# A change to a kernel

A Trainium2 kernel in raw Bass. Each change is traced through the code before it is run; then its result is given, and at the end why.

## The inputs

From the reference program:

~~~python
kernel_name = 'mk_conv_preact_d1_conv_nchw512_r2_c320a2'
_drawn_inputs = setup_inputs
def setup_inputs(seed: int=0):
    np.random.seed(seed)
    _w = jnp.asarray
    def _rec_inputs():
        import jax
        import jax.numpy as jnp
        _gk = jax.random.key(seed)
        x = -9.26e-05 + 0.9999 * jax.random.normal(jax.random.fold_in(_gk, 1), (32, 256, 48, 48), jnp.float32)
        return x
    x = _rec_inputs()
    def _L0_conv_setup():
        import jax, jax.numpy as jnp
        import numpy as np
        K = 3
        M = 4
        key = jax.random.key(seed)
        ks = jax.random.split(key, 10)
        N, C, H, W = (32, 256, 48, 48)
        Cm = C // M
        P = 256
        sc = 0.05
        x = jax.random.normal(ks[0], (N, C, H, W), jnp.float32)
        Wc = jax.random.normal(ks[1], (Cm, C), jnp.float32) * sc
        bc = jax.random.normal(ks[2], (Cm,), jnp.float32) * sc
        Wkk = jax.random.normal(ks[3], (K * K,), jnp.float32) * sc
        bkk = jax.random.normal(ks[4], (K * K,), jnp.float32) * sc
        Wck = jax.random.normal(ks[5], (Cm, 2), jnp.float32) * sc
        bck = jax.random.normal(ks[6], (Cm,), jnp.float32) * sc
        b_ad = jax.random.normal(ks[7], (Cm,), jnp.float32) * sc
        Wf = jax.random.normal(ks[8], (P, Cm), jnp.float32) * sc
        bf = jax.random.normal(ks[9], (P,), jnp.float32) * sc
        return {'x': x, 'Wc': Wc, 'bc': bc, 'Wkk': Wkk, 'bkk': bkk, 'Wck': Wck, 'bck': bck, 'b_ad': b_ad, 'Wf': Wf, 'bf': bf}
    _L0_conv_all = _L0_conv_setup()
    _L0_conv_in = {k: v for k, v in _L0_conv_all.items() if k in ('Wc', 'bc', 'Wkk', 'bkk', 'Wck', 'bck', 'b_ad', 'Wf', 'bf')}
    del _L0_conv_all
    return {'x': x, 'L0_conv_Wc': _L0_conv_in['Wc'], 'L0_conv_bc': _L0_conv_in['bc'], 'L0_conv_Wkk': _L0_conv_in['Wkk'], 'L0_conv_bkk': _L0_conv_in['bkk'], 'L0_conv_Wck': _L0_conv_in['Wck'], 'L0_conv_bck': _L0_conv_in['bck'], 'L0_conv_b_ad': _L0_conv_in['b_ad'], 'L0_conv_Wf': _L0_conv_in['Wf'], 'L0_conv_bf': _L0_conv_in['bf']}
def setup_inputs(seed=0):
    import zlib
    import numpy as np
    out = dict(_drawn_inputs(seed))
    spreads = {}
    factors = {'L0_conv_bc': 4.168,
     'L0_conv_Wkk': 64.0,
     'L0_conv_bkk': 8.0,
     'L0_conv_b_ad': 8.0,
     'L0_conv_bf': 4.329}
    for name, (base, spread) in spreads.items():
        noise = np.random.default_rng([zlib.crc32(name.encode()), seed]).standard_normal(out[name].shape)
        drawn = base * np.exp(spread * noise) if base else spread * noise
        out[name] = jnp.asarray(drawn.astype(out[name].dtype))
    for name, factor in factors.items():
        out[name] = (out[name] * factor).astype(out[name].dtype)
    return out
~~~

## The kernel

This version passes the check below.

~~~python
from contextlib import ExitStack
import numpy as np
import concourse.bass as bass
import concourse.mybir as mybir
from concourse.alu_op_type import AluOpType as ALU
ACT = mybir.ActivationFunctionType
F32 = mybir.dt.float32
F16 = mybir.dt.float16
BF16 = mybir.dt.bfloat16
I32 = mybir.dt.int32
AX = mybir.AxisListType
P = 128
HALVES = 2
SIDE = 48
PIX = SIDE * SIDE
C = P * HALVES
CM = 64
K = 3
TAPS = K * K
TERMS = 3
BLOCK = SIDE // K
GROUP = 8
EPS = 1e-5
HROWS = SIDE // 2
HPIX = HROWS * SIDE
CHUNKS = 3
CROWS = HROWS // CHUNKS
CPIX = CROWS * SIDE
MAIN_ROWS = 10
MAIN = MAIN_ROWS * SIDE
REST_ROWS = HROWS - 2 * MAIN_ROWS
REST = REST_ROWS * SIDE
LEFT = 2
PITCH = LEFT + SIDE + 2
RING = 8
AHEAD = 5
FIRST, PAST = -3, 2
MEAN, NEG = TAPS, TAPS + 1
FEATS = TAPS + 2
XN_BOUND = 136.0
F16_SAFE = 30000.0
EXPONENT_BITS = 0x7F800000
BANK = 512
CONV_BANKS = (0, 1)
F_BANK = 2
STATS_BANK = 7
OUT_UNITS = ((0, 0, 5), (0, 1, 3), (0, 2, 5), (1, 0, 3), (1, 2, 5), (1, 1, 3))
AIDED = (1, 3)
DIRECT = (0, 2, 4, 5)
PIECES = ((0, MAIN, 0, MAIN), (MAIN, MAIN, HPIX, MAIN), (2 * MAIN, REST, 2 * MAIN, HPIX))
def count(images, add, per=1):
    return images * per + add
def wait(eng, sem, images, add=0, per=1):
    value = count(images, add, per)
    if not isinstance(value, int) or value > 0:
        eng.wait_ge(sem, value)
CONST_COLS = {
    "wc_t": HALVES * P,
    "wf_t": HALVES * P,
    "bc": 1,
    "b_ad": 1,
    "bf": HALVES,
    "kk": 2 * TAPS,
    "ck": 3 * CM,
    "bc_row": CM,
    "group_avg": P,
    "group_var": P,
    "ones": P,
}
def build(nc, x, consts, out):
    N = x.shape[0]
    assert N % 2 == 0 and N >= 2 * RING + AHEAD
    ctx = ExitStack()
    with ctx:
        def sb(name, shape, dt=F32):
            return ctx.enter_context(nc.sbuf_tensor(name, shape, dt))
        def sem(name):
            return ctx.enter_context(nc.semaphore(name))
        const = sb("const", [P, sum(CONST_COLS.values())])
        first = dict(zip(CONST_COLS, np.cumsum([0, *CONST_COLS.values()]).tolist()))
        def part(name):
            return const[:, first[name]:first[name] + CONST_COLS[name]]
        bcs, bads, bfs, bcr = (part(name) for name in ("bc", "b_ad", "bf", "bc_row"))
        gavg, gvar, ones = (part(name) for name in ("group_avg", "group_var", "ones"))
        wct = part("wc_t").rearrange("p (t o) -> p t o", t=HALVES)
        wft = part("wf_t").rearrange("p (t o) -> p t o", t=HALVES)
        kk = part("kk").rearrange("p (k l) -> p k l", k=2)
        ck = part("ck").rearrange("p (k o) -> p k o", k=3)
        out_bias = sb("out_bias", [P, HALVES])
        bnd = sb("bnd", [P, 16])
        wc_abs = sb("wc_abs", [P, HALVES, CM])
        bc_abs = sb("bc_abs", [P, CM])
        f_bound = sb("f_bound", [P, CM])
        X = sb("X", [P, RING, HALVES, PIX])
        lone = sb("lone", [P, HALVES, 2 * MAIN])
        unused = sb("unused", [P, HALVES, PIX], BF16)
        feats = sb("feats", [P, 2, HALVES, FEATS])
        proj_in = sb("proj_in", [P, 2, HALVES, FEATS])
        neg_mean = sb("neg_mean", [P, 2])
        sq = sb("sq", [P, 2, HALVES])
        norm = sb("norm", [P, 2, 5])
        wcn_t = sb("wcn_t", [P, 2, HALVES, P])
        pool_g = sb("pool_g", [P, 2, TAPS])
        mean_act = sb("mean_act", [P, 2, TAPS + 1])
        f_bias = sb("f_bias", [P, 2])
        dyn_a = sb("dyn_a", [P, TAPS, CM])
        dyn_b = sb("dyn_b", [P, TAPS, CM])
        dyn_hi = sb("dyn_hi", [P, 2, TAPS, CM], F16)
        dyn_lo = sb("dyn_lo", [P, 2, TAPS, CM], F16)
        f32 = sb("f32", [P, HROWS, SIDE])
        f_hi = sb("f_hi", [P, 2, HROWS + 2, PITCH], F16)
        f_lo = sb("f_lo", [P, 2, HROWS + 2, PITCH], F16)
        Y = sb("Y", [P, 2, HPIX])
        ps = ctx.enter_context(nc.psum_tensor("ps", [P, 8, BANK], F32))
        pst = ps[:, STATS_BANK, :]
        const_in = sem("const_in")
        pads_zero = sem("pads_zero")
        setup_dve = sem("setup_dve")
        bound_mm = sem("bound_mm")
        bias_mm = sem("bias_mm")
        weights_ready = sem("weights_ready")
        loaded = [[sem(f"loaded_{b}_{t}") for t in range(HALVES)] for b in range(RING)]
        stored = [[sem(f"stored_{b}_{t}") for t in range(HALVES)] for b in range(RING)]
        means = sem("means")
        maxima = sem("maxima")
        gmean_mm = sem("gmean_mm")
        neg_ready = sem("neg_ready")
        squares = sem("squares")
        gvar_mm = sem("gvar_mm")
        var_ready = sem("var_ready")
        feats_read = sem("feats_read")
        std_ready = sem("std_ready")
        norm_step = sem("norm_step")
        wcn_ready = sem("wcn_ready")
        proj_mm = sem("proj_mm")
        relu_ready = sem("relu_ready")
        fbias_ready = sem("fbias_ready")
        gains_ready = sem("gains_ready")
        dyn_step = sem("dyn_step")
        dyn_hi_ready = sem("dyn_hi_ready")
        dyn_lo_ready = sem("dyn_lo_ready")
        f_mm = sem("f_mm")
        f_evac = sem("f_evac")
        flo_ready = sem("flo_ready")
        halo_hi = sem("halo_hi")
        halo_lo = sem("halo_lo")
        conv_begun = sem("conv_begun")
        main_mm = sem("main_mm")
        rest_mm = sem("rest_mm")
        y_main = sem("y_main")
        y_rest = sem("y_rest")
        out_mm = sem("out_mm")
        result = sem("result")
        evacuated = sem("evacuated")
        added = sem("added")
        xd = x.rearrange("n (p t) f -> n p t f", t=HALVES)
        od = out.rearrange("n (p t) f -> n p t f", t=HALVES)
        DYN_STEPS, NORM_STEPS, UNITS = 4, 3, len(OUT_UNITS)
        def over_images(eng, step):
            def at(i, u, lap):
                def im(k):
                    turns, slot = divmod(u + k, RING)
                    return i + k, slot, lap + turns
                return im
            for i in range(FIRST, RING):
                step(at(i, i % RING, i // RING))
            laps = (N - AHEAD) // RING
            with eng.Fori(1, laps) as lap:
                for u in range(RING):
                    step(at(lap * RING + u, u, lap))
            for i in range(RING * laps, N + PAST):
                step(at(i, i % RING, i // RING))
        def inside(i):
            return not isinstance(i, int) or 0 <= i < N
        def wait_loaded(eng, u, lap, t):
            eng.wait_ge(loaded[u][t], (lap + 1) * 16)
        def wait_left(eng, image, k):
            if k in AIDED:
                wait(eng, evacuated, image, AIDED.index(k) + 1, len(AIDED))
            else:
                wait(eng, result, image, DIRECT.index(k) + 1, len(DIRECT))
        def unit_out(u, k):
            t, piece, _ = OUT_UNITS[k]
            _, width, at, apart = PIECES[piece]
            if apart == width:
                return X[:, u, t, at:at + 2 * width].rearrange("p (b f) -> p b f", b=2)
            return X[:, u, t, :].rearrange("p (b f) -> p b f", b=2)[:, :, at:at + width]
        def unit_psum(k):
            _, piece, bank = OUT_UNITS[k]
            return ps[:, bank:bank + 2, 0:PIECES[piece][1]]
        def unit_lone(k):
            t, piece, _ = OUT_UNITS[k]
            return lone[:, t, :].rearrange("p (b f) -> p b f", b=2)
        block = ctx.enter_context(nc.Block())
        @block.sync
        def _(sp):
            sp.dma_start(const[:], consts).then_inc(const_in, 16)
            for b in range(RING):
                for t in range(HALVES):
                    sp.dma_start(X[:, b, t, :], xd[b, :, t, :]).then_inc(loaded[b][t], 16)
            def step(im):
                new, slot, turns = im(AHEAD)
                prev, pu, _ = im(-1)
                for t in range(HALVES):
                    if inside(new) and not (isinstance(new, int) and new < RING):
                        sp.wait_ge(stored[slot][t], turns * 16)
                        sp.dma_start(X[:, slot, t, :], xd[new, :, t, :]).then_inc(loaded[slot][t], 16)
                for t in range(HALVES):
                    if inside(prev):
                        sp.wait_ge(result, count(prev, 2 * (t + 1), len(DIRECT)))
                        sp.wait_ge(added, count(prev, 2 * (t + 1), len(DIRECT)))
                        sp.dma_start(od[prev, :, t, :], X[:, pu, t, :]).then_inc(stored[pu][t], 16)
            over_images(sp, step)
            for b in range(RING):
                for t in range(HALVES):
                    sp.wait_ge(stored[b][t], 16 * len(range(b, N, RING)))
        @block.gpsimd
        def _(pool):
            nc.gpsimd.memset(feats[:], 0.0).then_inc(pads_zero, 1)
            nc.gpsimd.memset(f_hi[:], 0.0).then_inc(pads_zero, 1)
            nc.gpsimd.memset(f_lo[:], 0.0).then_inc(pads_zero, 1)
            pool.wait_ge(weights_ready, 1)
            def step(im):
                def add_x(k, image):
                    n, u, lap = image
                    if inside(n):
                        pool.wait_ge(evacuated, count(n, AIDED.index(k) + 1, len(AIDED)))
                        nc.gpsimd.tensor_tensor(unit_out(u, k), unit_out(u, k), unit_lone(k), ALU.add) \
                            .then_inc(added, 2)
                def weight_sums(image):
                    n, u, lap = image
                    if not inside(n):
                        return
                    pool.wait_ge(gains_ready, count(n, 1))
                    wait(pool, dyn_lo_ready, n)
                    w0 = ck[:, 0:1, :].to_broadcast([P, TAPS, CM])
                    w1 = ck[:, 1:2, :].to_broadcast([P, TAPS, CM])
                    b0 = ck[:, 2:3, :].to_broadcast([P, TAPS, CM])
                    g = pool_g[:, u % 2, :].unsqueeze(2).to_broadcast([P, TAPS, CM])
                    s = mean_act[:, u % 2, 0:TAPS].unsqueeze(2).to_broadcast([P, TAPS, CM])
                    nc.gpsimd.tensor_tensor(dyn_a[:], w0, g, ALU.mult).then_inc(dyn_step, 1)
                    nc.gpsimd.tensor_tensor(dyn_b[:], w1, s, ALU.mult).then_inc(dyn_step, 1)
                    pool.wait_ge(dyn_step, count(n, 2, DYN_STEPS))
                    nc.gpsimd.tensor_tensor(dyn_a[:], dyn_a[:], dyn_b[:], ALU.add).then_inc(dyn_step, 1)
                    pool.wait_ge(dyn_step, count(n, 3, DYN_STEPS))
                    nc.gpsimd.tensor_tensor(dyn_a[:], dyn_a[:], b0, ALU.add).then_inc(dyn_step, 1)
                def f_low(image):
                    n, u, lap = image
                    if inside(n):
                        pool.wait_ge(f_evac, count(n, 2, 2))
                        inner = (slice(None), u % 2, slice(1, 1 + HROWS), slice(LEFT, LEFT + SIDE))
                        nc.gpsimd.tensor_tensor(f_lo[inner], f32[:], f_hi[inner], ALU.subtract) \
                            .then_inc(flo_ready, 1)
                add_x(3, im(-2))
                weight_sums(im(1))
                add_x(1, im(-1))
                f_low(im(1))
            over_images(pool, step)
        @block.scalar
        def _(act):
            act.wait_ge(pads_zero, 1)
            def step(im):
                def unit(k, image):
                    n, u, lap = image
                    if inside(n):
                        t, _, _ = OUT_UNITS[k]
                        wait(act, added, n, 2 * AIDED.index(k) - 2, 2 * len(AIDED))
                        act.wait_ge(out_mm, count(n, k + 1, UNITS))
                        nc.scalar.activation(unit_lone(k), unit_psum(k), ACT.Identity,
                                             bias=out_bias[:, t:t + 1]).then_inc(evacuated, 1)
                def square_sum(t, image):
                    n, u, lap = image
                    if inside(n):
                        act.wait_ge(neg_ready, count(n, 1))
                        wait(act, squares, n, t - 1, HALVES)
                        nc.scalar.activation(unused[:, t], X[:, u, t, :], ACT.Square,
                                             bias=neg_mean[:, u % 2:u % 2 + 1],
                                             accum_out=sq[:, u % 2, t:t + 1]).then_inc(squares, 1)
                def channel_mean(t, image):
                    n, u, lap = image
                    if inside(n):
                        wait_loaded(act, u, lap, t)
                        wait(act, means, n, t - 1, HALVES)
                        wait(act, squares, n, t - 1, HALVES)
                        if t == 0:
                            wait(act, feats_read, n, -1)
                        nc.scalar.activation(unused[:, t], X[:, u, t, :], ACT.Identity, scale=1.0 / PIX,
                                             accum_out=feats[:, u % 2, t, MEAN:MEAN + 1]).then_inc(means, 1)
                def deviation(image):
                    n, u, lap = image
                    if inside(n):
                        act.wait_ge(var_ready, count(n, 1))
                        nc.scalar.activation(norm[:, u % 2, 1:2], norm[:, u % 2, 0:1], ACT.Sqrt) \
                            .then_inc(std_ready, 1)
                def f_out(image):
                    n, u, lap = image
                    if not inside(n):
                        return
                    act.wait_ge(fbias_ready, count(n, 1))
                    if isinstance(n, int) and n == 0:
                        act.wait_ge(pads_zero, 3)
                    act.wait_ge(f_mm, count(n, CHUNKS, CHUNKS))
                    src = ps[:, F_BANK:F_BANK + CHUNKS, 0:CPIX].rearrange("p b (r w) -> p b r w", w=SIDE)
                    bias = f_bias[:, u % 2:u % 2 + 1]
                    rows = f_hi[:, u % 2, 1:1 + HROWS, LEFT:LEFT + SIDE]
                    nc.scalar.activation(rows.rearrange("p (b r) w -> p b r w", b=CHUNKS), src, ACT.Relu,
                                         bias=bias).then_inc(f_evac, 1)
                    wait(act, flo_ready, n)
                    nc.scalar.activation(f32[:].rearrange("p (b r) w -> p b r w", b=CHUNKS), src, ACT.Relu,
                                         bias=bias).then_inc(f_evac, 1)
                def weights_high(image):
                    n, u, lap = image
                    if inside(n):
                        act.wait_ge(dyn_step, count(n, DYN_STEPS, DYN_STEPS))
                        nc.scalar.activation(dyn_hi[:, u % 2], dyn_a[:], ACT.Relu).then_inc(dyn_hi_ready, 1)
                square_sum(0, im(2))
                square_sum(1, im(2))
                weights_high(im(1))
                unit(1, im(-1))
                channel_mean(0, im(3))
                deviation(im(2))
                channel_mean(1, im(3))
                f_out(im(1))
                unit(3, im(-1))
            over_images(act, step)
        @block.vector
        def _(dve):
            done = [0]
            def link(ins):
                done[0] += 1
                ins.then_inc(setup_dve, 1)
                dve.wait_ge(setup_dve, done[0])
            def pow2_below(col):
                c = bnd[:, col:col + 1].bitcast(I32)
                link(nc.vector.tensor_scalar(c, c, EXPONENT_BITS, None, ALU.bitwise_and))
            dve.wait_ge(const_in, 16)
            link(nc.vector.scalar_tensor_tensor(out=wc_abs[:], in0=wct[:, :, 0:CM], scalar=-1.0, in1=wct[:, :, 0:CM],
                                                op0=ALU.mult, op1=ALU.max))
            link(nc.vector.scalar_tensor_tensor(out=bc_abs[:], in0=bcr[:], scalar=-1.0, in1=bcr[:],
                                                op0=ALU.mult, op1=ALU.max))
            link(nc.vector.tensor_reduce(bnd[:, 6:8], kk[:], AX.X, ALU.max, apply_absolute_value=True))
            link(nc.vector.tensor_reduce(bnd[:, 8:11], ck[:], AX.X, ALU.max, apply_absolute_value=True))
            dve.wait_ge(bound_mm, 1)
            link(nc.vector.scalar_tensor_tensor(out=f_bound[:], in0=pst[:, 0:CM], scalar=XN_BOUND, in1=bc_abs[:],
                                                op0=ALU.mult, op1=ALU.add))
            link(nc.vector.tensor_reduce(bnd[:, 2:3], f_bound[:], AX.X, ALU.max))
            link(nc.vector.tensor_scalar(bnd[:, 3:4], bnd[:, 2:3], 1e-20, 1.0 / F16_SAFE, ALU.max, ALU.mult))
            link(nc.vector.reciprocal(bnd[:, 4:5], bnd[:, 3:4]))
            pow2_below(4)
            link(nc.vector.reciprocal(bnd[:, 5:6], bnd[:, 4:5]))
            link(nc.vector.scalar_tensor_tensor(out=bnd[:, 11:12], in0=bnd[:, 2:3], scalar=bnd[:, 6:7],
                                                in1=bnd[:, 7:8], op0=ALU.mult, op1=ALU.add))
            link(nc.vector.scalar_tensor_tensor(out=bnd[:, 11:12], in0=bnd[:, 11:12], scalar=bnd[:, 8:9],
                                                in1=bnd[:, 10:11], op0=ALU.mult, op1=ALU.add))
            link(nc.vector.scalar_tensor_tensor(out=bnd[:, 11:12], in0=bnd[:, 2:3], scalar=bnd[:, 9:10],
                                                in1=bnd[:, 11:12], op0=ALU.mult, op1=ALU.add))
            link(nc.vector.tensor_scalar(bnd[:, 11:12], bnd[:, 11:12], 1e-20, 1.0 / F16_SAFE, ALU.max, ALU.mult))
            link(nc.vector.reciprocal(bnd[:, 12:13], bnd[:, 11:12]))
            pow2_below(12)
            link(nc.vector.reciprocal(bnd[:, 13:14], bnd[:, 12:13]))
            dve.wait_ge(bias_mm, 1)
            link(nc.vector.tensor_tensor(out_bias[:], pst[:, CM:CM + HALVES], bfs[:], ALU.add))
            link(nc.vector.tensor_scalar(wft[:], wft[:], bnd[:, 5:6], bnd[:, 13:14], ALU.mult, ALU.mult))
            link(nc.vector.tensor_scalar(wct[:], wct[:], bnd[:, 4:5], None, ALU.mult))
            link(nc.vector.tensor_scalar(bcs[:], bcs[:], bnd[:, 4:5], None, ALU.mult))
            link(nc.vector.tensor_scalar(kk[:, 0, :], kk[:, 0, :], bnd[:, 5:6], None, ALU.mult))
            link(nc.vector.tensor_scalar(ck[:], ck[:], bnd[:, 12:13], None, ALU.mult))
            link(nc.vector.tensor_scalar(ck[:, 1, :], ck[:, 1, :], bnd[:, 5:6], None, ALU.mult))
            nc.vector.memset(bnd[:, 14:15], 1.0).then_inc(weights_ready, 1)
            def step(im):
                cols = slice(LEFT, LEFT + SIDE)
                def unit(k, image):
                    n, u, lap = image
                    if inside(n):
                        t, _, _ = OUT_UNITS[k]
                        dve.wait_ge(out_mm, count(n, k + 1, UNITS))
                        nc.vector.scalar_tensor_tensor(out=unit_out(u, k), in0=unit_psum(k),
                                                       scalar=out_bias[:, t:t + 1], in1=unit_out(u, k),
                                                       op0=ALU.add, op1=ALU.add).then_inc(result, 1)
                def gains(image):
                    n, u, lap = image
                    if inside(n):
                        dve.wait_ge(proj_mm, count(n, 1))
                        wait(dve, f_evac, n, -2, 2)
                        wait(dve, dyn_step, n, 2 - 2 * DYN_STEPS, DYN_STEPS)
                        nc.vector.tensor_scalar(f_bias[:, u % 2:u % 2 + 1], pst[:, 4 + NEG:5 + NEG], bcs[:], None,
                                                ALU.add).then_inc(fbias_ready, 1)
                        nc.vector.tensor_scalar(mean_act[:, u % 2], pst[:, 4:4 + TAPS + 1], bcs[:], 0.0,
                                                ALU.add, ALU.max).then_inc(relu_ready, 1)
                        dve.wait_ge(relu_ready, count(n, 1))
                        nc.vector.scalar_tensor_tensor(out=pool_g[:, u % 2, :], in0=kk[:, 0, :],
                                                       scalar=mean_act[:, u % 2, MEAN:MEAN + 1],
                                                       in1=kk[:, 1, :], op0=ALU.mult, op1=ALU.add) \
                            .then_inc(gains_ready, 1)
                def maximum(t, k, image):
                    n, u, lap = image
                    if inside(n):
                        if isinstance(n, int) and n == 0:
                            dve.wait_ge(pads_zero, 1)
                        wait_loaded(dve, u, lap, t)
                        rows = slice(BLOCK * SIDE * k, BLOCK * SIDE * (k + 1))
                        nc.vector.tensor_reduce(
                            feats[:, u % 2, t, K * k:K * (k + 1)],
                            X[:, u, t, rows].rearrange("p (h l w) -> p l h w", h=BLOCK, l=K),
                            AX.XY, ALU.max).then_inc(maxima, 1)
                def y_main_out(image):
                    n, u, lap = image
                    if inside(n):
                        dve.wait_ge(main_mm, count(n, 1))
                        nc.vector.tensor_copy(Y[:, u % 2, 0:2 * MAIN].rearrange("p (b f) -> p b f", b=2),
                                              ps[:, 0:2, 0:MAIN]).then_inc(y_main, 1)
                def y_rest_out(image):
                    n, u, lap = image
                    if inside(n):
                        dve.wait_ge(rest_mm, count(n, 1))
                        for q in range(2):
                            lanes = slice(CM * q, CM * (q + 1))
                            nc.vector.tensor_copy(Y[lanes, u % 2, 2 * MAIN:HPIX], ps[lanes, q, 0:REST]) \
                                .then_inc(y_rest, 1)
                def variance(image):
                    n, u, lap = image
                    if inside(n):
                        dve.wait_ge(gvar_mm, count(n, 1))
                        nc.vector.tensor_scalar(norm[:, u % 2, 0:1], pst[:, 2:3], pst[:, 3:4], EPS,
                                                ALU.add, ALU.add).then_inc(var_ready, 1)
                        dve.wait_ge(neg_ready, count(n, 1))
                        dve.wait_ge(maxima, count(n, HALVES * K, HALVES * K))
                        dve.wait_ge(means, count(n, HALVES, HALVES))
                        nc.vector.tensor_scalar(proj_in[:, u % 2], feats[:, u % 2], neg_mean[:, u % 2:u % 2 + 1],
                                                None, ALU.add).then_inc(feats_read, 1)
                def normalise(image):
                    n, u, lap = image
                    if inside(n):
                        dve.wait_ge(std_ready, count(n, 1))
                        var, std, r0, e, half = (norm[:, u % 2, q:q + 1] for q in range(5))
                        nc.vector.reciprocal(r0, std).then_inc(norm_step, 1)
                        dve.wait_ge(norm_step, count(n, 1, NORM_STEPS))
                        nc.vector.scalar_tensor_tensor(out=e, in0=r0, scalar=var, in1=r0,
                                                       op0=ALU.mult, op1=ALU.mult).then_inc(norm_step, 1)
                        dve.wait_ge(norm_step, count(n, 2, NORM_STEPS))
                        nc.vector.tensor_scalar(half, e, -0.5, 1.5, ALU.mult, ALU.add).then_inc(norm_step, 1)
                        dve.wait_ge(norm_step, count(n, 3, NORM_STEPS))
                        wait(dve, f_mm, n, -CHUNKS, CHUNKS)
                        nc.vector.tensor_scalar(wcn_t[:, u % 2], wct[:], r0, half, ALU.mult, ALU.mult) \
                            .then_inc(wcn_ready, 1)
                def negate_mean(image):
                    n, u, lap = image
                    if inside(n):
                        dve.wait_ge(gmean_mm, count(n, 1))
                        wait(dve, squares, n, -HALVES, HALVES)
                        nc.vector.tensor_scalar(neg_mean[:, u % 2:u % 2 + 1], pst[:, 0:1], pst[:, 1:2], -1.0,
                                                ALU.add, ALU.mult).then_inc(neg_ready, 1)
                def halo(f, ready, per, sem_out, image):
                    n, u, lap = image
                    if inside(n):
                        dve.wait_ge(ready, count(n, 1, per))
                        nc.vector.tensor_copy(f[0:CM, u % 2, 1 + HROWS, cols], f[CM:P, u % 2, 1, cols]) \
                            .then_inc(sem_out, 1)
                        nc.vector.tensor_copy(f[CM:P, u % 2, 0, cols], f[0:CM, u % 2, HROWS, cols]) \
                            .then_inc(sem_out, 1)
                def weights_low(image):
                    n, u, lap = image
                    if inside(n):
                        dve.wait_ge(dyn_hi_ready, count(n, 1))
                        nc.vector.scalar_tensor_tensor(out=dyn_lo[:, u % 2].rearrange("p k o -> p (k o)"),
                                                       in0=dyn_a[:].rearrange("p k o -> p (k o)"), scalar=0.0,
                                                       in1=dyn_hi[:, u % 2].rearrange("p k o -> p (k o)"),
                                                       op0=ALU.max, op1=ALU.subtract).then_inc(dyn_lo_ready, 1)
                unit(5, im(-2))
                gains(im(1))
                maximum(0, 0, im(3))
                maximum(0, 1, im(3))
                maximum(0, 2, im(3))
                unit(0, im(-1))
                weights_low(im(1))
                maximum(1, 0, im(3))
                maximum(1, 1, im(3))
                maximum(1, 2, im(3))
                y_main_out(im(0))
                variance(im(2))
                normalise(im(2))
                negate_mean(im(3))
                halo(f_hi, f_evac, 2, halo_hi, im(1))
                unit(2, im(-1))
                y_rest_out(im(0))
                halo(f_lo, flo_ready, 1, halo_lo, im(1))
                unit(4, im(-1))
            over_images(dve, step)
        @block.tensor
        def _(pe):
            pe.wait_ge(const_in, 16)
            for t in range(HALVES):
                mm = nc.tensor.matmul(pst[:, CM + t:CM + t + 1], wft[0:CM, t, :], bads[0:CM, :],
                                      start=True, stop=True)
            mm.then_inc(bias_mm, 1)
            pe.wait_ge(setup_dve, 1)
            for t in range(HALVES):
                mm = nc.tensor.matmul(pst[:, 0:CM], ones[:], wc_abs[:, t, :],
                                      start=(t == 0), stop=(t == HALVES - 1))
            mm.then_inc(bound_mm, 1)
            pe.wait_ge(weights_ready, 1)
            def step(im):
                def conv(rows, term, image):
                    n, u, lap = image
                    if not inside(n):
                        return
                    if rows == MAIN_ROWS:
                        tiles = ((0, 0, 0), (1, 1, MAIN_ROWS), (0, 1, MAIN_ROWS), (1, 0, 0))
                    else:
                        tiles = ((0, 0, 2 * MAIN_ROWS), (1, 1, 2 * MAIN_ROWS))
                    if term == 0:
                        if rows == MAIN_ROWS:
                            pe.wait_ge(halo_hi, count(n, 2, 2))
                            pe.wait_ge(halo_lo, count(n, 2, 2))
                            pe.wait_ge(dyn_lo_ready, count(n, 1))
                            wait(pe, y_rest, n, 0, 2)
                        else:
                            pe.wait_ge(y_main, count(n, 1))
                        pe.sem_inc(conv_begun, 1)
                    w, f = ((dyn_hi, f_hi), (dyn_lo, f_hi), (dyn_hi, f_lo))[term]
                    for tap in range(TAPS):
                        dy, dx = divmod(tap, K)
                        for q, h, r in tiles:
                            lanes = slice(CM * q, CM * (q + 1))
                            mm = nc.tensor.matmul(
                                ps[CM * h:CM * (h + 1), CONV_BANKS[q], 0:rows * SIDE],
                                w[lanes, u % 2, tap, :],
                                f[lanes, u % 2, r + dy:r + dy + rows, LEFT - 1 + dx:LEFT - 1 + dx + SIDE],
                                start=(term == 0 and tap == 0), stop=(term == TERMS - 1 and tap == TAPS - 1))
                    if term == TERMS - 1:
                        mm.then_inc(main_mm if rows == MAIN_ROWS else rest_mm, 1)
                def project_f(image):
                    n, u, lap = image
                    if not inside(n):
                        return
                    pe.wait_ge(wcn_ready, count(n, 1))
                    wait(pe, f_evac, n, 0, 2)
                    for c in range(CHUNKS):
                        if c == 1 and inside(n - 2):
                            wait_left(pe, n - 2, 1)
                        for t in range(HALVES):
                            for h in range(2):
                                at = HPIX * h + CPIX * c
                                mm = nc.tensor.matmul(ps[CM * h:CM * (h + 1), F_BANK + c, 0:CPIX],
                                                      wcn_t[:, u % 2, t, 0:CM], X[:, u, t, at:at + CPIX],
                                                      start=(t == 0), stop=(t == HALVES - 1))
                        mm.then_inc(f_mm, 1)
                def unit(k, image):
                    n, u, lap = image
                    if not inside(n):
                        return
                    t, piece, bank = OUT_UNITS[k]
                    at, width, _, _ = PIECES[piece]
                    if k == 0:
                        pe.wait_ge(y_main, count(n, 1))
                        pe.wait_ge(y_rest, count(n, 2, 2))
                    if k == 1 and isinstance(n, int) and n == 0:
                        pe.wait_ge(f_evac, count(n + 1, 2, 2))
                    if k == 3 and inside(n + 2):
                        pe.wait_ge(f_evac, count(n + 2, 2, 2))
                    if k >= 2:
                        wait_left(pe, n, k - 2)
                    elif inside(n - 1):
                        wait_left(pe, n - 1, UNITS - 2 + k)
                    for q in range(2):
                        lanes = slice(CM * q, CM * (q + 1))
                        mm = nc.tensor.matmul(ps[:, bank + q, 0:width], wft[lanes, t, :],
                                              Y[lanes, u % 2, at:at + width],
                                              start=True, stop=True)
                    mm.then_inc(out_mm, 1)
                def group_mean(image):
                    n, u, lap = image
                    if inside(n):
                        pe.wait_ge(means, count(n, HALVES, HALVES))
                        wait(pe, var_ready, n)
                        nc.tensor.matmul(pst[:, 0:HALVES], gavg[:], feats[:, u % 2, :, MEAN],
                                         start=True, stop=True).then_inc(gmean_mm, 1)
                def group_var(image):
                    n, u, lap = image
                    if inside(n):
                        pe.wait_ge(squares, count(n, HALVES, HALVES))
                        wait(pe, relu_ready, n)
                        nc.tensor.matmul(pst[:, 2:2 + HALVES], gvar[:], sq[:, u % 2, :],
                                         start=True, stop=True).then_inc(gvar_mm, 1)
                def project(image):
                    n, u, lap = image
                    if inside(n):
                        pe.wait_ge(wcn_ready, count(n, 1))
                        if inside(n + 1):
                            pe.wait_ge(neg_ready, count(n + 1, 1))
                        for t in range(HALVES):
                            mm = nc.tensor.matmul(pst[:, 4:4 + FEATS], wcn_t[:, u % 2, t, :],
                                                  proj_in[:, u % 2, t, :],
                                                  start=(t == 0), stop=(t == HALVES - 1))
                        mm.then_inc(proj_mm, 1)
                conv(MAIN_ROWS, 0, im(0))
                unit(0, im(-1))
                conv(MAIN_ROWS, 1, im(0))
                unit(1, im(-1))
                conv(MAIN_ROWS, 2, im(0))
                group_var(im(2))
                project_f(im(1))
                group_mean(im(3))
                conv(REST_ROWS, 0, im(0))
                unit(2, im(-1))
                conv(REST_ROWS, 1, im(0))
                unit(3, im(-1))
                conv(REST_ROWS, 2, im(0))
                unit(4, im(-1))
                project(im(2))
                unit(5, im(-1))
            over_images(pe, step)
def kernel(x, L0_conv_Wc, L0_conv_bc, L0_conv_Wkk, L0_conv_bkk, L0_conv_Wck, L0_conv_bck,
           L0_conv_b_ad, L0_conv_Wf, L0_conv_bf):
    import concourse.bacc as bacc
    from concourse.bass_utils import run_bass_kernel_spmd
    x = np.asarray(x)
    n = x.shape[0]
    def twice(a, axis):
        return np.concatenate([np.asarray(a)] * 2, axis)
    def every(a):
        return np.broadcast_to(np.asarray(a).reshape(1, -1), (P, np.size(a)))
    groups = np.kron(np.eye(P * HALVES // GROUP), np.ones((GROUP // HALVES,) * 2))
    consts = {
        "wc_t": twice(np.asarray(L0_conv_Wc).T.reshape(P, HALVES, CM), 2),
        "wf_t": twice(np.asarray(L0_conv_Wf).reshape(P, HALVES, CM).transpose(2, 1, 0), 0),
        "bc": twice(L0_conv_bc, 0),
        "b_ad": twice(L0_conv_b_ad, 0),
        "bf": np.asarray(L0_conv_bf),
        "kk": np.concatenate([every(L0_conv_Wkk), every(L0_conv_bkk)], 1),
        "ck": np.concatenate([every(np.asarray(L0_conv_Wck).T), every(L0_conv_bck)], 1),
        "bc_row": every(L0_conv_bc),
        "group_avg": (groups / GROUP).astype(np.float32),
        "group_var": (groups / (GROUP * PIX)).astype(np.float32),
        "ones": np.ones((P, P), np.float32),
    }
    arrays = {
        "x": x.reshape(n, C, PIX),
        "consts": np.concatenate([consts[name].reshape(P, cols) for name, cols in CONST_COLS.items()], 1),
    }
    nc = bacc.Bacc("TRN2", target_bir_lowering=False, num_devices=1)
    args = [nc.dram_tensor(k, a.shape, mybir.dt.from_np(a.dtype), kind="ExternalInput").ap()
            for k, a in arrays.items()]
    out = nc.dram_tensor("out", (n, C, PIX), F32, kind="ExternalOutput").ap()
    build(nc, *args, out)
    r = run_bass_kernel_spmd(nc, [arrays], core_ids=[0])
    return r.results[0]["out"].reshape(x.shape)
~~~

## The check

Each version is built for the chip and then run in the instruction-level simulator with its race detector on. The run must end, and the outputs must be finite and agree with the reference within bounds. A version can fail by a data race, a semaphore race, a deadlock, NaN or inf, wrong values, a read of memory that it has not written, or a refusal by the build. The simulator fills memory that was never written with NaN and refuses most reads of bytes that still belong to an earlier tile. The race detector takes semaphore waits and drains, with what follows from them, as order. Queue order serves between TensorE's matmuls and transposes, except in the row-tile case below; on another engine it does not order a compute instruction's write after an earlier compute instruction's read, whatever the distance. It also counts as data races, when nothing orders them, two engines on one PSUM bank and 32-partition quadrant, reads included; two matmuls from different row tiles of one tiling mode into one bank and quadrant; and two Pool instructions in which different Q7 cores both read or both write the same 16 partitions, the cores being counted from each operand's start partition. A wait on an engine's compute instruction covers its earlier compute instructions. Most reads of SBUF or PSUM bytes last written under another tensor's name are refused, padding included.

## Change 1, to the kernel above

~~~diff
--- before.py
+++ after.py
@@ -252,9 +252,9 @@
                         nc.gpsimd.tensor_tensor(f_lo[inner], f32[:], f_hi[inner], ALU.subtract) \
                             .then_inc(flo_ready, 1)
                 add_x(3, im(-2))
-                weight_sums(im(1))
                 add_x(1, im(-1))
                 f_low(im(1))
+                weight_sums(im(2))
             over_images(pool, step)
         @block.scalar
         def _(act):
@@ -297,6 +297,7 @@
                     if not inside(n):
                         return
                     act.wait_ge(fbias_ready, count(n, 1))
+                    wait(act, rest_mm, n, -1)
                     if isinstance(n, int) and n == 0:
                         act.wait_ge(pads_zero, 3)
                     act.wait_ge(f_mm, count(n, CHUNKS, CHUNKS))
@@ -312,10 +313,11 @@
                     n, u, lap = image
                     if inside(n):
                         act.wait_ge(dyn_step, count(n, DYN_STEPS, DYN_STEPS))
+                        wait(act, rest_mm, n, -1)
                         nc.scalar.activation(dyn_hi[:, u % 2], dyn_a[:], ACT.Relu).then_inc(dyn_hi_ready, 1)
                 square_sum(0, im(2))
+                weights_high(im(1))
                 square_sum(1, im(2))
-                weights_high(im(1))
                 unit(1, im(-1))
                 channel_mean(0, im(3))
                 deviation(im(2))
@@ -454,9 +456,11 @@
                     n, u, lap = image
                     if inside(n):
                         dve.wait_ge(ready, count(n, 1, per))
-                        nc.vector.tensor_copy(f[0:CM, u % 2, 1 + HROWS, cols], f[CM:P, u % 2, 1, cols]) \
+                        nc.vector.tensor_reduce(f[0:CM, u % 2, 1 + HROWS, cols],
+                                                f[CM:P, u % 2, 1, cols].unsqueeze(2), AX.X, ALU.max) \
                             .then_inc(sem_out, 1)
-                        nc.vector.tensor_copy(f[CM:P, u % 2, 0, cols], f[0:CM, u % 2, HROWS, cols]) \
+                        nc.vector.tensor_reduce(f[CM:P, u % 2, 0, cols],
+                                                f[0:CM, u % 2, HROWS, cols].unsqueeze(2), AX.X, ALU.max) \
                             .then_inc(sem_out, 1)
                 def weights_low(image):
                     n, u, lap = image
@@ -467,18 +471,18 @@
                                                        in1=dyn_hi[:, u % 2].rearrange("p k o -> p (k o)"),
                                                        op0=ALU.max, op1=ALU.subtract).then_inc(dyn_lo_ready, 1)
                 unit(5, im(-2))
-                gains(im(1))
                 maximum(0, 0, im(3))
                 maximum(0, 1, im(3))
-                maximum(0, 2, im(3))
                 unit(0, im(-1))
                 weights_low(im(1))
+                maximum(0, 2, im(3))
                 maximum(1, 0, im(3))
                 maximum(1, 1, im(3))
-                maximum(1, 2, im(3))
                 y_main_out(im(0))
                 variance(im(2))
+                maximum(1, 2, im(3))
                 normalise(im(2))
+                gains(im(2))
                 negate_mean(im(3))
                 halo(f_hi, f_evac, 2, halo_hi, im(1))
                 unit(2, im(-1))
@@ -572,22 +576,19 @@
                     n, u, lap = image
                     if inside(n):
                         pe.wait_ge(means, count(n, HALVES, HALVES))
-                        wait(pe, var_ready, n)
+                        wait(pe, relu_ready, n)
                         nc.tensor.matmul(pst[:, 0:HALVES], gavg[:], feats[:, u % 2, :, MEAN],
                                          start=True, stop=True).then_inc(gmean_mm, 1)
                 def group_var(image):
                     n, u, lap = image
                     if inside(n):
                         pe.wait_ge(squares, count(n, HALVES, HALVES))
-                        wait(pe, relu_ready, n)
                         nc.tensor.matmul(pst[:, 2:2 + HALVES], gvar[:], sq[:, u % 2, :],
                                          start=True, stop=True).then_inc(gvar_mm, 1)
                 def project(image):
                     n, u, lap = image
                     if inside(n):
                         pe.wait_ge(wcn_ready, count(n, 1))
-                        if inside(n + 1):
-                            pe.wait_ge(neg_ready, count(n + 1, 1))
                         for t in range(HALVES):
                             mm = nc.tensor.matmul(pst[:, 4:4 + FEATS], wcn_t[:, u % 2, t, :],
                                                   proj_in[:, u % 2, t, :],
@@ -600,14 +601,14 @@
                 conv(MAIN_ROWS, 2, im(0))
                 group_var(im(2))
                 project_f(im(1))
-                group_mean(im(3))
+                project(im(2))
                 conv(REST_ROWS, 0, im(0))
                 unit(2, im(-1))
+                group_mean(im(3))
                 conv(REST_ROWS, 1, im(0))
                 unit(3, im(-1))
                 conv(REST_ROWS, 2, im(0))
                 unit(4, im(-1))
-                project(im(2))
                 unit(5, im(-1))
             over_images(pe, step)
 def kernel(x, L0_conv_Wc, L0_conv_bc, L0_conv_Wkk, L0_conv_bkk, L0_conv_Wck, L0_conv_bck,
~~~

### Trace

1. The hunks, in order.
 - Pool: `weight_sums` moves from im(1) mid-step to im(2) at step end (`dyn_a`, `dyn_b`).
 - ACT `f_out`: adds a wait on `rest_mm`, count(n,-1).
 - ACT `weights_high`: adds the same wait, and moves between the two `square_sum` calls.
 - DVE `halo`: two `tensor_copy` become `tensor_reduce` max over an added axis of size 1 (`f_hi`, `f_lo`, fp16).
 - DVE order: `gains` moves to im(2) after `normalise`; `maximum(0,2)` and `maximum(1,2)` move later.
 - PE `group_mean`: `var_ready` wait becomes `relu_ready`. `group_var` loses `relu_ready`. `project` loses `neg_ready` of n+1.
 - PE order: `project(im(2))` goes after `project_f`; `group_mean(im(3))` goes after unit 2.

2. Bank 7 (`pst`) loses three waits, so every PE write and DVE read there is listed for step i.
 - PE writes: `group_var(i+2)` columns 2:4, `project(i+2)` columns 4:15, `group_mean(i+3)` columns 0:2.
 - DVE reads: `variance(i+2)`, `gains(i+2)`, `negate_mean(i+3)`.
 - Can `group_var(i+2)` meet `negate_mean(i+2)`? It waits for `squares` of i+2, and each square follows `neg_ready`, count(n,1). Ordered.
 - Can `project(i+2)` meet the variance read? `wcn_ready` of i+2 comes from DVE after `variance(i+2)`. Ordered.
 - Can `group_mean(i+3)` meet the gains reads? `relu_ready` >= i+3 is raised by the second gains read, and covers the `f_bias` read before it. `gains(i+2)` is the (i+3)th increment. Ordered.
 - The old partners `gains(i+1)` are covered because `group_mean(i+2)` waited for them earlier on PE.
 The three removed waits are therefore replaced.

3. The accumulation in bank 7: `project` issues t=0 with start and t=1 directly after it, with no other bank 7 matmul between. The Trainium skill's PSUM page says a start clears bits and not data, so columns 0:4 survive.

4. Does `gains`, one step earlier, overwrite live slots? For n=i+2 it writes `f_bias`, `mean_act`, `pool_g` in slot i%2, last used by image i.
 - `wait(dve, f_evac, n, -2, 2)` is 2i+2, both evacuations of image i.
 - `dyn_step` is 4n-6 = 4i+2, the two products of image i, which read `pool_g` and `mean_act`.
 - `f_out(i+1)` in the same step reads the other slot.
 Both producers ran in step i-1, so the waits can be met.

5. `weight_sums(i+2)` writes `dyn_a`. Its wait `dyn_lo_ready` >= i+2 needs `weights_low(i+1)`, which itself waited for `weights_high(i+1)`; both readers are finished. `dyn_b` was last read by the sum of i+1, covered on Pool by its wait at 3 of 4. For n=0 at i=-2 no wait is needed and `gains(0)` runs in that same step.

6. The double-buffered operands of the convolution: `weights_high(i+1)` writes `dyn_hi` slot (i+1)%2, last read by conv(i-1). Previously the late chain through gains and `proj_mm` gave the order. Now `rest_mm` >= n-1 = i says images 0..i-1 are finished. The increment sits on the last rest matmul and covers the main ones. `weights_low` inherits it through `dyn_hi_ready`. The same count in `f_out(i+1)` guards `f_hi`, and through `f_evac` guards `f_lo` and the halo rows. For n=0 and 1 the value is -1 or 0 and no wait is emitted.

7. Same-engine hazards on DVE after the reorder.
 - `maximum(0,0,i+3)` writes `feats` slot (i+1)%2, read by `variance(i+1)` last step. The `norm_step` waits of `normalise(i+1)` cover that read.
 - `maximum(1,2,i+3)` is now behind `variance(i+2)`, which reads slot i%2. The other slot is written; no overlap.
 - `variance(i+2)` requires `maxima` >= 6(i+3), the last from `maximum(1,2,i+2)` in step i-1. Complete.
 - `negate_mean(i+3)` rewrites the `neg_mean` read by `variance(i+1)` and squares of i+1: `norm_step` and `squares` cover them.
 - `wcn_t` slot i%2 was read by `project(i)` (step i-2) and `project_f(i)` (step i-1). `f_mm` >= 3(i+1) covers both in PE order.
 - `norm` columns of image i were read by `normalise(i)`; the own `relu_ready` wait in `gains(i)` closes that.

8. Could the earlier `project` close a cycle? PE at `project(i+2)` needs `normalise(i+2)`. That needs `y_main_out(i)` (main conv already issued), `gvar_mm` (issued), and `deviation(i+2)`. ACT before deviation needs `dyn_step` of i+1 and `rest_mm` = i, both from step i-1, unit 1 of i-1 (issued on PE), and loads. `channel_mean(0,i+3)` wants `feats_read` >= i+2, from last step. Nothing asks for a later PE instruction.

9. `group_mean(i+3)` is now behind unit 2 of i-1, which waits for DVE unit 0, placed early. DVE stands at `negate_mean(i+3)` and then goes on to halo and unit 2; PE unit 4 asks for DVE unit 2 only afterwards. PE unit 3 wants `f_evac` of i+1, and `f_out(i+1)` depends on `f_mm`, last step's `fbias_ready`, `rest_mm` = i and `flo_ready` = i+1. All precede. Pool reaches `f_low(i+1)` before it blocks in `weight_sums(i+2)`.

10. Ends. At i=-3: `group_mean(0)`, `negate_mean(0)`. At i=-2: `group_var(0)`, `project(0)`, `gains(0)`, then `group_mean(1)` with `relu_ready` 1. Middle, i=10: `weights_high(11)` waits `dyn_step` 48 and `rest_mm` 10. At i=N-2 `inside(N)` drops image N from gains and sums; image N-1 was summed at i=N-3 and rounded at i=N-2. Counts agree.

11. Operands of the new reduce: input [64,48,1], output [64,48], fp16 in SBUF, axis X, max. One element passes through fp32 and back exactly. It accumulates no sum, and the partition shift is the same as the copy's. A builder objection to an fp16 output is conceivable but the printed lines show none. The scalar skill pages restrict no such form.

12. Forecast: a pass. The riskiest access is the `dyn_hi` write running a step ahead of its old chain, closed by `wait(act, rest_mm, n, -1)`; next is bank 7, closed by `wait(pe, relu_ready, n)` in `group_mean`. The remaining doubt is the builder's view of the fp16 maximum.

Verdict before the run: it passes the check (chance of passing: 89 in 100).

### Result

The version passed the check.

## Why change 1 passed

A near version failed with a data race:

~~~text
RaceCondition: Single-core race (core 0)
WRITE(dyn_hi) without proper synchronization with prior op READ(dyn_hi) which is PE instruction #186, but this WRITE is only synchronized with PE instructions through #167.
Prior Instruction I-3873 :  PE Matmult out=[dt.float32@ps_set:[[4096, 64], [1, 192]]] in=[dt.float16@f_lo_set+1041:[[2704, 64], [52, 4], [1, 48]], dt.float16@dyn_hi_set:[[1152, 64], [1, 64]]] start_tensor_calc=False stop_tensor_calc=False tile_size=(64, 64) tile_position=(0, 0) 
[cut]
~~~

From that version to this one:

~~~diff
--- before.py
+++ after.py
@@ -298,4 +298,5 @@
                         return
                     act.wait_ge(fbias_ready, count(n, 1))
+                    wait(act, rest_mm, n, -1)
                     if isinstance(n, int) and n == 0:
                         act.wait_ge(pads_zero, 3)
@@ -313,4 +314,5 @@
                     if inside(n):
                         act.wait_ge(dyn_step, count(n, DYN_STEPS, DYN_STEPS))
+                        wait(act, rest_mm, n, -1)
                         nc.scalar.activation(dyn_hi[:, u % 2], dyn_a[:], ACT.Relu).then_inc(dyn_hi_ready, 1)
                 square_sum(0, im(2))
~~~

The easiest place to break is the `dyn_hi` write. In the starting kernel `project(im(2))` came after `conv(REST_ROWS, 2, im(0))`. Thus `proj_mm` for image i+1 followed conv(i-1), and `gains`, `gains_ready` and `dyn_step` carried that order to `weights_high(im(1))`. The change puts `project` before the rest convolution, so this chain no longer covers the rest convolution's reads; the main convolution of image i-1 still comes before `project` on PE.

`wait(act, rest_mm, n, -1)` replaces it. For n = i+1 it asks for i, and the i-th increment sits on the last rest matmul of image i-1, the previous user of slot (i+1)%2.

The near version lacks both added waits, and its message names a write of `dyn_hi` against PE #186, ordered only through #167. The cited matmul has 192 columns (4 rows of 48) and reads `f_lo` at 1041 = 20*52+1 with `dyn_hi` at 0: rest rows, third term, tap 0, slot 0. The image is likely 0 and the writer likely `weights_high` of image 2.

The deciding rule comes from the check and the message: a write needs a semaphore order after another engine's earlier read. The added wait in `weights_high` supplies it. The same wait in `f_out` has the same count and comes later on ACT, so it adds no further order; a version with only one of them was not run.

On a chip. No chip run of this version is shown, and a pass in the simulator leaves that open.

The trace in hindsight. The forecast was right. Step 6 decided it: it found the lost chain and the `rest_mm` count that replaces it. Step 4 has one false statement: "Both producers ran in step i-1". `f_out(i)` did, but `weight_sums(im(2))` for image i runs in step i-2; the counts 2i+2 and 4i+2 stand, and so does the conclusion. The other counts recount correctly, among them `dyn_step` 48 and `rest_mm` 10 for image 11. The result settles the doubt of steps 11 and 12 about the fp16 maximum: the build accepts it and the values agree. It also agrees with steps 8 to 10 on progress and ends.

To carry over. When a matmul whose semaphore feeds a later chain is moved ahead of other matmuls on the TensorE queue, list the double-buffered operands that the chain protected, and check that each rewrite now waits on a count covering the last matmul that reads the old slot.
